# A change to a kernel

A Trainium2 kernel in raw Bass. Each change is traced through the code before it is run; then its result is given, and at the end why.

## The inputs

From the reference program:

~~~python
kernel_name = 'mk_seq_preln_d1_jaxref_r8_45c972'
~~~

The reference program's inputs, by name, type and shape:

~~~text
L0_attn_x: float32 [32, 256, 128]
L0_attn_Wq: float32 [4, 128, 128]
L0_attn_bq: float32 [4, 128]
L0_attn_Wk: float32 [4, 128, 128]
L0_attn_bk: float32 [4, 128]
L0_attn_Wv: float32 [4, 128, 128]
L0_attn_bv: float32 [4, 128]
L0_attn_Wo: float32 [4, 128, 128]
L0_attn_bo: float32 [4, 128]
L0_attn_u_bias: float32 [4, 16, 8]
L0_attn_W1: float32 [4, 512, 128]
L0_attn_b1: float32 [4, 512]
L0_attn_W2: float32 [4, 128, 512]
L0_attn_b2: float32 [4, 128]
L0_attn_ln1_w: float32 [4, 128]
L0_attn_ln1_b: float32 [4, 128]
L0_attn_ln2_w: float32 [4, 128]
L0_attn_ln2_b: float32 [4, 128]
L0_ffn_router_w: float32 [16, 128]
L0_ffn_correction_bias: float32 [16]
L0_ffn_gate_w: float32 [16, 128, 32]
L0_ffn_up_w: float32 [16, 128, 32]
L0_ffn_down_w: float32 [16, 32, 128]
L0_ffn_shared_gate_w: float32 [256, 128]
L0_ffn_shared_up_w: float32 [256, 128]
L0_ffn_shared_down_w: float32 [128, 256]
~~~

## The kernel

This version passes the check below. Parts that the changes do not touch are left out, as marked.

~~~python
from contextlib import ExitStack
import numpy as np
import concourse.bass as bass
from concourse import mybir
F32 = mybir.dt.float32
BF16 = mybir.dt.bfloat16
ALU = mybir.AluOpType
ACT = mybir.ActivationFunctionType
AX_X = mybir.AxisListType.X
B, S, D = 32, 256, 128
H, HD = 16, 8
LAYERS, DI = 4, 512
T = S // 128
N = LAYERS * B
FC = DI // 128
SCALE = HD ** -0.5
PARTS_Q = (0, 0, 0, 1, 1, 2)
PARTS_K = (0, 1, 2, 0, 1, 0)
NB = len(PARTS_Q)
ROT0 = NB * HD
MROW = 2 * NB * HD
STACK = MROW + 2
RING = 4
STEPS = 12
PR = 6
VW = 32
MASK = -1.0e30
STACK_DMAS = 3 * NB
PER = 4
E, G, EH = 16, 4, 32
HS = 256
NT = B * T
GU = E * EH + HS
HIGH, LOW = 3.0e38, -3.0e38
def wait_alone(eng, sem, value, apart):
    if not isinstance(value, int):
        eng.wait_ge(sem, value)
        eng.sem_inc(apart, 1)
    elif value > 0:
        eng.wait_ge(sem, value)
def at_least(eng, sem, value):
    if not isinstance(value, int) or value > 0:
        eng.wait_ge(sem, value)
def capped(value, most):
    return min(value, most) if isinstance(value, int) else value
def bf16_parts(x):
    import ml_dtypes
    parts = []
    for _ in range(3):
        p = x.astype(ml_dtypes.bfloat16)
        parts.append(p)
        x = x - p.astype(np.float64)
    return parts
def position_tables():
    import ml_dtypes
    inv = (1.0 / np.float32(10000.0) ** (np.arange(0, HD, 2, dtype=np.float32) / np.float32(HD))).astype(np.float64)
    angle = np.arange(S, dtype=np.float64)[:, None] * inv[None, :]
    sin, cos = np.sin(angle), np.cos(angle)
    turn = np.zeros((128, 2, T, 2 * 64), np.float32)
    for t in range(T):
        rows = slice(t * 128, t * 128 + 128)
        s64 = np.repeat(sin[rows], H, axis=1)
        c64 = np.repeat(cos[rows], H, axis=1)
        turn[:, 0, t] = np.concatenate([s64, s64], axis=1)
        turn[:, 1, t] = np.concatenate([c64, -c64], axis=1)
    key = np.concatenate([cos, sin], axis=1).T
    parts = bf16_parts(key)
    stack = np.concatenate([parts[p] for p in PARTS_K] + [np.ones((2, S), ml_dtypes.bfloat16)], axis=0)
    q, k = np.arange(128)[:, None], np.arange(128)[None, :]
    mask = np.tile(np.where(k > q, np.float32(MASK), np.float32(0)), (1, 4)).astype(ml_dtypes.bfloat16)
    return {
        "c_turn": turn.reshape(128, -1),
        "c_keys": np.ascontiguousarray(stack),
        "c_mask": np.ascontiguousarray(mask),
        "c_maskT": np.ascontiguousarray(np.tile(mask[:, 0:128].T, (1, 4))),
        "c_eye": np.eye(128, dtype=np.float32),
        "c_eyeb": np.eye(128).astype(ml_dtypes.bfloat16),
    }
def layers_program(nc, a, h_all):
    with ExitStack() as ctx:
        def sb(name, shape, dt=F32):
            return ctx.enter_context(nc.sbuf_tensor(name, shape, dt))
        def sem(name):
            return ctx.enter_context(nc.semaphore(name))
        bank = ctx.enter_context(nc.psum_tensor("bank", [128, 8, 512], F32))
        def bank16(i):
            return bank[:, i, :].bitcast(BF16)
        w_qkv = sb("w_qkv", [128, LAYERS, 3 * D])
        w_o = sb("w_o", [128, LAYERS, D])
        w_1 = sb("w_1", [128, DI])
        w_2 = sb("w_2", [128, LAYERS, FC, D])
        b_qkv = sb("b_qkv", [128, LAYERS, 3 * D])
        b_u = sb("b_u", [128, LAYERS, D])
        b_o = sb("b_o", [128, LAYERS, D])
        b_2 = sb("b_2", [128, LAYERS, D])
        ln_cols = sb("ln_cols", [128, LAYERS, 4])
        b_1 = sb("b_1", [128, LAYERS, FC])
        turn = sb("turn", [128, 2, T, D])
        mask = sb("mask", [128, 4, 128], BF16)
        maskT = sb("maskT", [128, 4, 128], BF16)
        eye = sb("eye", [128, 128])
        eyeb = sb("eyeb", [128, 128], BF16)
        expo = sb("expo", [128, 16])
        stats0 = sb("stats0", [128, PER * T, 6])
        mv0 = sb("mv0", [128, PER * T, 2])
        ve0 = sb("ve0", [128, PER * T])
        rstd0 = sb("rstd0", [128, PER * T])
        stats1 = sb("stats1", [128, T, 6])
        mv1 = sb("mv1", [128, T, 2])
        ve1 = sb("ve1", [128, T])
        rstd1 = sb("rstd1", [128, T])
        xn1 = sb("xn1", [128, T, D])
        xn1T = sb("xn1T", [128, S])
        feats = sb("feats", [128, T, 3, D])
        qu = sb("qu", [128, T, D])
        turn_s = sb("turn_s", [128, T, D])
        turn_c = sb("turn_c", [128, T, D])
        rest = sb("rest", [128, T, 3, D])
        parts = sb("parts", [128, T, 3, 3, D], BF16)
        base = sb("base", [128, 2, 3, 3, S], BF16)
        v_tok = sb("v_tok", [128, RING, T, D])
        v_pad = sb("v_pad", [128, 2, T, H, VW])
        qstack = sb("qstack", [STACK, RING, H, S], BF16)
        kstack = sb("kstack", [STACK, RING, H, S], BF16)
        negmax = sb("negmax", [128, 2, T, H])
        negparts = sb("negparts", [128, T, 2, H], BF16)
        negrows = sb("negrows", [2 * H, S], BF16)
        probs = sb("probs", [128, PR, 512])
        ctxT_raw = sb("ctxT_raw", [128, 4, S])
        rsum = sb("rsum", [128, T, H])
        ctx_tok = sb("ctx_tok", [128, T, D])
        ctxT = sb("ctxT", [128, S])
        stats2 = sb("stats2", [128, T, 6])
        mv2 = sb("mv2", [128, T, 2])
        ve2 = sb("ve2", [128, T])
        rstd2 = sb("rstd2", [128, T])
        xn2 = sb("xn2", [128, T, D])
        xn2T = sb("xn2T", [128, S])
        hidden = sb("hidden", [128, FC, S])
        x_landed = sem("x_landed")
        consts_landed = sem("consts_landed")
        keys_landed = sem("keys_landed")
        prefilled = sem("prefilled")
        zeros_filled = sem("zeros_filled")
        apart_dve, apart_pool, apart_sp = (sem(f"apart_{e}") for e in ("dve", "pool", "sp"))
        stats0_done = sem("stats0_done")
        mv0_ready = sem("mv0_ready")
        ve0_ready = sem("ve0_ready")
        rstd0_ready = sem("rstd0_ready")
        ln0_done = sem("ln0_done")
        w1_landed = sem("w1_landed")
        stats1_done = sem("stats1_done")
        mv1_ready = sem("mv1_ready")
        ve1_ready = sem("ve1_ready")
        rstd1_ready = sem("rstd1_ready")
        xn1_ready = sem("xn1_ready")
        xn1_turned = sem("xn1_turned")
        xn1T_ready = sem("xn1T_ready")
        qkv_done = sem("qkv_done")
        qk_ready = sem("qk_ready")
        v_ready = sem("v_ready")
        qu_ready = sem("qu_ready")
        turn_steps = sem("turn_steps")
# ... lines 164 to 186 left out
        bo_added = sem("bo_added")
        h1_ready = sem("h1_ready")
        stats2_done = sem("stats2_done")
        mv2_ready = sem("mv2_ready")
        ve2_ready = sem("ve2_ready")
        rstd2_ready = sem("rstd2_ready")
        xn2_ready = sem("xn2_ready")
        xn2_turned = sem("xn2_turned")
        xn2T_ready = sem("xn2T_ready")
        up_done = sem("up_done")
        gelu_done = sem("gelu_done")
        down_done = sem("down_done")
        b2_added = sem("b2_added")
        h2_ready = sem("h2_ready")
        x_tiles = a["x"].rearrange("b (t p) d -> p b t d", p=128)
        X_DMAS = B // PER
        def mod(n, m):
            return n % m
        def layer(n):
            return n // B
        CONST_DMAS = 14
        FIRST_LOOP, LAST_LOOP = 2, 31
        LAST_SLOT = N + 5
        def slots(eng, slot):
            for s in range(-1, 4 * FIRST_LOOP):
                slot(s, s % 4)
            with eng.Fori(FIRST_LOOP, LAST_LOOP) as g:
                for u in range(4):
                    slot(4 * g + u, u)
            for s in range(4 * LAST_LOOP, LAST_SLOT):
                slot(s, s % 4)
        def live(n):
            return not isinstance(n, int) or 0 <= n < N
        block = ctx.enter_context(nc.Block())
        @block.sync
        def _(sp):
            sp.dma_start(eye[:], a["c_eye"]).then_inc(consts_landed, 16)
            for c in range(X_DMAS):
                w = B // X_DMAS
                sp.dma_start(h_all[:, c * w:(c + 1) * w], x_tiles[:, c * w:(c + 1) * w]).then_inc(x_landed, 16)
            sp.dma_start(eyeb[:], a["c_eyeb"]).then_inc(consts_landed, 16)
            sp.dma_start(w_qkv[:], a["w_qkv"].rearrange("l p n -> p l n")).then_inc(consts_landed, 16)
            sp.dma_start(ln_cols[:], a["ln_cols"].rearrange("p (l c) -> p l c", l=LAYERS)).then_inc(consts_landed, 16)
            sp.dma_start(b_qkv[:], a["b_qkv"].rearrange("(o l) n -> o l n", o=1).broadcast_to([128, LAYERS, 3 * D])).then_inc(consts_landed, 16)
            sp.dma_start(b_u[:], a["u"].rearrange("(o l) n -> o l n", o=1).broadcast_to([128, LAYERS, D])).then_inc(consts_landed, 16)
            sp.dma_start(turn[:], a["c_turn"].rearrange("p (a t n) -> p a t n", a=2, t=T)).then_inc(consts_landed, 16)
            sp.dma_start(mask[:], a["c_mask"].rearrange("p (a n) -> p a n", a=4)).then_inc(consts_landed, 16)
            sp.dma_start(maskT[:], a["c_maskT"].rearrange("p (a n) -> p a n", a=4)).then_inc(consts_landed, 16)
            for r in range(RING):
                sp.dma_start(kstack[ROT0:STACK, r],
                             a["c_keys"].rearrange("p (o n) -> p o n", o=1).broadcast_to([STACK - ROT0, H, S])
                             ).then_inc(keys_landed, 16)
            sp.dma_start(b_o[:], a["bo"].rearrange("(o l) n -> o l n", o=1).broadcast_to([128, LAYERS, D])).then_inc(consts_landed, 16)
            sp.dma_start(b_2[:], a["b2"].rearrange("(o l) n -> o l n", o=1).broadcast_to([128, LAYERS, D])).then_inc(consts_landed, 16)
            sp.dma_start(w_o[:], a["w_o"].rearrange("l p n -> p l n")).then_inc(consts_landed, 16)
            sp.dma_start(b_1[:], a["b_1"].rearrange("p (l c) -> p l c", l=LAYERS)).then_inc(consts_landed, 16)
            sp.dma_start(w_2[:], a["w_2"].rearrange("l (c p) n -> p l c n", p=128)).then_inc(consts_landed, 16)
            sp.dma_start(w_1[:], a["w_1"][0]).then_inc(w1_landed, 16)
            def slot(s, u):
                n, r = s - 3, (u - 3) % RING
                if live(n):
                    wait_alone(sp, negrows_ready, n + 1, apart_sp)
                    for i in range(2):
                        sp.dma_start(qstack[MROW + i:MROW + i + 1, r], negrows[i * H:(i + 1) * H, :]
                                     ).then_inc(negrows_landed, 16)
                n, r = s - 1, (u - 1) % RING
                if live(n):
                    wait_alone(sp, base_ready, 3 * (n + 1), apart_sp)
                    wait_alone(sp, scoresT_done, STEPS * (n - 3), apart_sp)
                    for c in range(NB):
                        rows = slice(c * HD, (c + 1) * HD)
                        rot_rows = slice(ROT0 + c * HD, ROT0 + (c + 1) * HD)
                        p = r % 2
                        sp.dma_start(qstack[rows, r], base[:, p, PARTS_Q[c], 0]).then_inc(stack_landed[r], 16)
                        sp.dma_start(kstack[rows, r], base[:, p, PARTS_K[c], 1]).then_inc(stack_landed[r], 16)
                        sp.dma_start(qstack[rot_rows, r], base[:, p, PARTS_Q[c], 2]).then_inc(stack_landed[r], 16)
            def next_w1(ly):
# ... lines 264 to 269 left out
                g1 = (B * ly + 4) // 4
                with sp.Fori(g0, g1) as g:
                    for u in range(4):
                        slot(4 * g + u, u)
                slot(4 * g1, 0)
                next_w1(ly)
                for u in range(1, 4):
                    slot(4 * g1 + u, u)
                g0 = g1 + 1
            with sp.Fori(g0, LAST_LOOP) as g:
                for u in range(4):
                    slot(4 * g + u, u)
            for s in range(4 * LAST_LOOP, LAST_SLOT):
                slot(s, s % 4)
        @block.tensor
        def _(pe):
            def f1(n):
                pe.wait_ge(xn1_ready, 2 * (n + 1))
                at_least(pe, base_ready, 3 * n)
                for t in range(T):
                    last = pe.transpose(bank[:, 5, t * 128:(t + 1) * 128], xn1[:, t], eye[:])
                last.then_inc(xn1_turned, 1)
            def f2(n, t):
                b = 5 + t
                pe.wait_ge(xn1T_ready, n + 1)
                if t == 1:
                    at_least(pe, negrows_ready, n - 2)
                pe.matmul(bank[:, b, 0:3 * D], xn1T[:, t * 128:(t + 1) * 128], w_qkv[:, layer(n)],
                          start=True, stop=True).then_inc(qkv_done, 1)
            def f3(n, j):
                b = 5 + j % 2
                need = (1, 3, 4)[j]
                pe.wait_ge(qk_split, 4 * n + need)
                pe.wait_ge(rot_split, 4 * n + need)
                if j == 0:
                    pe.wait_ge(v_ready, 2 * n + 1)
                if j == 1:
                    pe.wait_ge(v_ready, 2 * n + 2)
                    at_least(pe, gelu_done, FC * (n - 4))
                if j == 2:
                    pe.wait_ge(base_ready, 3 * n + 1)
                o = bank16(b)[:, 0:3 * S].rearrange("p (s t c) -> p s t c", s=3, t=T)
                for src in range(3):
                    for t in range(T):
                        last = pe.transpose(o[:, src, t], parts[:, t, j, src], eyeb[:])
                last.then_inc(parts_turned, 1)
            def m_bank(n, u, k):
# ... lines 317 to 321 left out
                if k < 4:
                    pe.matmul(bank[:, b, :], eyeb[:], mask[:], start=True, stop=True)
                    for i in range(4):
                        hd = 4 * k + i
                        last = pe.matmul(bank[:, b, i * 128:(i + 1) * 128], qstack[0:MROW, r, hd, 0:128],
                                         kstack[0:MROW, r, hd, 0:128], start=False, stop=True,
                                         skip_group_check=True)
                else:
                    two = bank[:, b, :].rearrange("p (h k) -> p h k", h=2)
                    pe.matmul(two[:, :, 128:256], eyeb[:], mask[:, 0:2], start=True, stop=True)
                    for i in range(2):
                        hd = 2 * (k - 4) + i
                        last = pe.matmul(two[:, i], qstack[0:MROW, r, hd, 128:256], kstack[0:MROW, r, hd, :],
                                         start=False, stop=True, skip_group_check=True)
                last.then_inc(scores_done, 1)
            def m1(n):
# ... lines 338 to 341 left out
                for t in range(T):
                    last = pe.transpose(bank16(6)[0:2 * H, t * 128:(t + 1) * 128],
                                        negparts[:, t].rearrange("p a h -> p (a h)"), eyeb[:])
                last.then_inc(neg_turned, 1)
            def a_bank(n, u, k):
# ... lines 347 to 350 left out
                b = 2 + k % 2
                grp, kind = k // 3, k % 3
                if kind < 2:
                    two = bank[:, b, :].rearrange("p (h q) -> p h q", h=2)
                    pe.matmul(two[:, :, 0:128], eyeb[:], maskT[:, 0:2], start=True, stop=True)
                    for i in range(2):
                        hd = 4 * grp + 2 * kind + i
                        last = pe.matmul(two[:, i], kstack[:, r, hd, 0:128], qstack[:, r, hd, :],
                                         start=False, stop=True, skip_group_check=True)
                else:
                    pe.matmul(bank[:, b, :], eyeb[:], maskT[:], start=True, stop=True)
                    for i in range(4):
                        hd = 4 * grp + i
                        last = pe.matmul(bank[:, b, i * 128:(i + 1) * 128], kstack[:, r, hd, 128:256],
                                         qstack[:, r, hd, 128:256], start=False, stop=True, skip_group_check=True)
                last.then_inc(scoresT_done, 1)
            def pv(n, u, grp):
                pe.wait_ge(exp_done, STEPS * n + 3 * grp + 3)
                if grp == 0:
                    pe.wait_ge(vpad_ready, n + 1)
                if grp % 2 == 0:
                    at_least(pe, context_out, 2 * n + grp // 2)
                v = u % 2
                c0 = (grp % 2) * S
                for i in range(4):
                    hd = 4 * grp + i
                    p0 = probs[:, (3 * grp + i // 2) % PR, (i % 2) * S:(i % 2 + 1) * S]
                    pe.matmul(bank[32 * i:32 * i + VW, 4, c0:c0 + S], v_pad[:, v, 0, hd], p0,
                              start=True, stop=True, skip_group_check=True)
                for i in range(4):
                    hd = 4 * grp + i
                    p1 = probs[:, (3 * grp + 2) % PR, i * 128:(i + 1) * 128]
                    last = pe.matmul(bank[32 * i:32 * i + VW, 4, c0 + 128:c0 + S], v_pad[:, v, 1, hd], p1,
                                     start=False, stop=True, skip_group_check=True)
                last.then_inc(context_done, 1)
            def b1(n, t):
                if t == 0:
                    pe.wait_ge(context_out, 2 * (n + 1))
                    at_least(pe, h2_ready, n)
                else:
                    pe.wait_ge(ctx_ready, 2 * n + 1)
                for grp in range(4):
                    last = pe.transpose(bank[:, 7, grp * 128:(grp + 1) * 128],
                                        ctxT_raw[:, grp, t * 128:(t + 1) * 128], eye[:])
                last.then_inc(context_turned, 1)
            def b2(n):
                pe.wait_ge(ctx_ready, 2 * (n + 1))
                for t in range(T):
                    last = pe.transpose(bank[:, 7, t * 128:(t + 1) * 128], ctx_tok[:, t], eye[:])
                last.then_inc(ctx_turned, 1)
            def b3(n):
                pe.wait_ge(ctxT_ready, n + 1)
                for t in range(T):
                    last = pe.matmul(bank[:, 7, t * 128:(t + 1) * 128], ctxT[:, t * 128:(t + 1) * 128],
                                     w_o[:, layer(n)], start=True, stop=True)
                last.then_inc(proj_done, 1)
            def b4(n):
                pe.wait_ge(xn2_ready, 2 * (n + 1))
                for t in range(T):
                    last = pe.transpose(bank[:, 7, t * 128:(t + 1) * 128], xn2[:, t], eye[:])
                last.then_inc(xn2_turned, 1)
            def b5(n, half):
                if half == 0:
                    pe.wait_ge(xn2T_ready, n + 1)
                    pe.wait_ge(w1_landed, 16 * (layer(n) + 1))
                else:
                    pe.wait_ge(v_ready, capped(2 * (n + 6), 2 * N))
                    pe.wait_ge(negrows_ready, capped(n + 3, N))
                b = 7 - half
                for i in range(2):
                    c = 2 * half + i
                    last = pe.matmul(bank[:, b, i * S:(i + 1) * S], w_1[:, c * 128:(c + 1) * 128], xn2T[:],
                                     start=True, stop=True)
                last.then_inc(up_done, 1)
            def b6(n):
                pe.wait_ge(gelu_done, FC * (n + 1))
                for t in range(T):
                    for c in range(FC):
                        last = pe.matmul(bank[:, 7, t * 128:(t + 1) * 128], hidden[:, c, t * 128:(t + 1) * 128],
                                         w_2[:, layer(n), c], start=(c == 0), stop=(c == FC - 1))
                last.then_inc(down_done, 1)
            pe.wait_ge(consts_landed, 16 * CONST_DMAS)
            pe.wait_ge(keys_landed, 16 * RING)
            pe.wait_ge(prefilled, 2)
            def slot(s, u):
                for k in range(STEPS):
                    if live(s - 2):
                        m_bank(s - 2, u - 2, k)
                    if k < 4 and live(s - 4):
                        a_bank(s - 4, u - 4, k + 8)
                    if k >= 4 and live(s - 3):
                        a_bank(s - 3, u - 3, k - 4)
                    if k == 9 and live(s - 3):
                        pv(s - 3, u - 3, 0)
                    if k in (0, 3, 6) and live(s - 4):
                        pv(s - 4, u - 4, 1 + k // 3)
                    if k == 0 and live(s):
                        f1(s)
                    if k == 1 and live(s - 3):
                        m1(s - 3)
                    if k in (2, 3) and live(s):
                        f2(s, k - 2)
                    if k == 2 and live(s - 5):
                        b4(s - 5)
                    if k == 3 and live(s - 5):
                        b5(s - 5, 0)
                    if k == 4 and live(s - 5):
                        b5(s - 5, 1)
                    if k == 7 and live(s - 5):
                        b6(s - 5)
                    if k in (8, 9) and live(s - 4):
                        b1(s - 4, k - 8)
                    if k == 10 and live(s - 4):
                        b2(s - 4)
                    if k == 11 and live(s - 4):
                        b3(s - 4)
                    if k in (8, 9, 10) and live(s):
                        f3(s, k - 8)
            slots(pe, slot)
        @block.scalar
        def _(act):
            def exp_bank(n, k):
                act.wait_ge(scoresT_done, STEPS * n + k + 1)
                at_least(act, context_done, 4 * n + (k - PR) // 3 + 1)
                act.activation(probs[:, k % PR], bank[:, 2 + k % 2, :], ACT.Exp, scale=SCALE).then_inc(exp_done, 1)
            def xn1T_out(n):
                act.wait_ge(xn1_turned, n + 1)
                at_least(act, qkv_done, 2 * n)
                act.activation(xn1T[:], bank[:, 5, 0:S], ACT.Identity, scale=ln_cols[:, layer(n), 0:1],
                               bias=ln_cols[:, layer(n), 1:2]).then_inc(xn1T_ready, 1)
            def xn2T_out(n):
                act.wait_ge(xn2_turned, n + 1)
                at_least(act, up_done, 2 * n)
                act.activation(xn2T[:], bank[:, 7, 0:S], ACT.Identity, scale=ln_cols[:, layer(n), 2:3],
                               bias=ln_cols[:, layer(n), 3:4]).then_inc(xn2T_ready, 1)
            def parts_out(n, u, j):
                act.wait_ge(parts_turned, 3 * n + j + 1)
                if j == 0 and not (isinstance(n, int) and n < 2):
                    act.wait_ge(stack_landed[(u - 2) % RING], 16 * STACK_DMAS * ((n - 2) // RING + 1))
                act.copy(base[:, u % 2, j].rearrange("p s c -> p (s c)"), bank16(5 + j % 2)[:, 0:3 * S]
                         ).then_inc(base_ready, 1)
            def context_copy(n, half):
                act.wait_ge(context_done, 4 * n + 2 * half + 2)
                at_least(act, context_turned, 2 * n)
                act.copy(ctxT_raw[:, 2 * half:2 * half + 2].rearrange("p g c -> p (g c)"), bank[:, 4, :]
                         ).then_inc(context_out, 1)
            def ctxT_out(n):
                act.wait_ge(ctx_turned, n + 1)
                at_least(act, proj_done, n)
                act.copy(ctxT[:], bank[:, 7, 0:S]).then_inc(ctxT_ready, 1)
            def gelu(n):
                for c in range(FC):
                    act.wait_ge(up_done, 2 * n + c // 2 + 1)
                    if c == 0:
                        at_least(act, down_done, n)
                    act.activation(hidden[:, c], bank[:, 7 - c // 2, (c % 2) * S:(c % 2 + 1) * S], ACT.Gelu,
                                   bias=b_1[:, layer(n), c:c + 1]).then_inc(gelu_done, 1)
            act.wait_ge(consts_landed, 16 * CONST_DMAS)
            def slot(s, u):
                for k in range(STEPS):
                    if k < 4 and live(s - 4):
                        exp_bank(s - 4, k + 8)
                    if k >= 4 and live(s - 3):
                        exp_bank(s - 3, k - 4)
                    if k == 0 and live(s):
                        xn1T_out(s)
                    if k == 1 and live(s - 4):
                        context_copy(s - 4, 0)
                    if k == 7 and live(s - 4):
                        context_copy(s - 4, 1)
                    if k == 2 and live(s - 5):
                        xn2T_out(s - 5)
                    if k == 5 and live(s - 5):
                        gelu(s - 5)
                    if k == 10 and live(s - 4):
                        ctxT_out(s - 4)
                    if k in (8, 9, 10) and live(s):
                        parts_out(s, u, k - 8)
            slots(act, slot)
        @block.vector
        def _(dve):
            dve.memset(expo[:], -0.5).then_inc(prefilled, 1)
            dve.wait_ge(x_landed, 16 * X_DMAS)
            with dve.Fori(0, B // PER) as c:
                for i in range(PER * T):
                    last = dve.bn_stats(stats0[:, i], h_all[:, c * PER + i // T, i % T])
                last.then_inc(stats0_done, 1)
                wait_alone(dve, stats0_done, c + 1, apart_dve)
                for i in range(PER * T):
                    last = dve.bn_aggr(mv0[:, i], stats0[:, i])
                last.then_inc(mv0_ready, 1)
                dve.wait_ge(rstd0_ready, c + 1)
                for i in range(PER * T):
                    tile = h_all[:, c * PER + i // T, i % T]
                    last = dve.tensor_scalar(tile, tile, mv0[:, i, 0:1], rstd0[:, i:i + 1], ALU.subtract, ALU.mult)
                last.then_inc(ln0_done, 1)
            dve.wait_ge(ln0_done, B // PER)
            def norm_stats(stats, mv, stats_sem, mv_sem, n):
                b = mod(n, B)
                for t in range(T):
                    last = dve.bn_stats(stats[:, t], h_all[:, b, t])
                last.then_inc(stats_sem, 1)
                wait_alone(dve, stats_sem, n + 1, apart_dve)
# ... lines 554 to 563 left out
            def stats_1(n):
                norm_stats(stats1, mv1, stats1_done, mv1_ready, n)
            def apply_1(n):
                norm_apply(xn1, mv1, rstd1, rstd1_ready, xn1_turned, xn1_ready, n)
            def stats_2(n):
                wait_alone(dve, h1_ready, n + 1, apart_dve)
                norm_stats(stats2, mv2, stats2_done, mv2_ready, n)
            def apply_2(n):
                norm_apply(xn2, mv2, rstd2, rstd2_ready, xn2_turned, xn2_ready, n)
            def qkv_out(n, u, t):
                dve.wait_ge(qkv_done, 2 * n + t + 1)
# ... lines 575 to 580 left out
            def split(n, lo, hi, split_sem):
                x, r = feats[:, :, lo:hi], rest[:, :, lo:hi]
                p = [parts[:, :, j, lo:hi] for j in range(3)]
                if lo == 0:
                    dve.wait_ge(qk_ready, 2 * (n + 1))
# ... lines 586 to 613 left out
            def divide(n, t):
# ... lines 615 to 618 left out
                at_least(dve, ctx_turned, n)
                dve.tensor_tensor(ctx_tok[:, t].rearrange("p (h w) -> p h w", w=HD), v[:, :, 0:HD],
                                  rsum[:, t].unsqueeze(2).broadcast_to([128, H, HD]), ALU.mult
                                  ).then_inc(ctx_ready, 1)
            def resid_1(n):
# ... lines 624 to 628 left out
            def resid_2(n):
# ... lines 630 to 633 left out
                dve.tensor_tensor(h, bank[:, 7, 0:S], h, ALU.add).then_inc(h2_ready, 1)
            dve.wait_ge(consts_landed, 16 * CONST_DMAS)
            def slot(s, u):
                if live(s - 3):
                    neg_parts(s - 3, u - 3)
                for k in range(STEPS):
                    if live(s - 2):
                        max_bank(s - 2, u - 2, k)
                    if k == 1 and live(s - 5):
                        apply_2(s - 5)
                    if k == 1 and live(s - 3):
                        negrows_out(s - 3)
                    if k in (2, 3) and live(s):
                        qkv_out(s, u, k - 2)
                    if k == 4 and live(s):
                        split(s, 0, 2, qk_split)
                    if k == 5 and live(s + 1):
                        stats_1(s + 1)
                    if k == 7 and live(s):
                        dve.wait_ge(rot_ready, s + 1)
                        split(s, 2, 3, rot_split)
                    if k == 7 and live(s - 5):
                        resid_2(s - 5)
                    if k in (8, 9) and live(s - 4):
                        divide(s - 4, k - 8)
                    if k == 10 and live(s + 1):
                        apply_1(s + 1)
                    if k == 11 and live(s - 4):
                        resid_1(s - 4)
                        stats_2(s - 4)
            slots(dve, slot)
        @block.gpsimd
        def _(pool):
            pool.memset(v_pad[:], 0.0).then_inc(zeros_filled, 1)
            pool.wait_ge(zeros_filled, 1)
            pool.memset(v_pad[:, :, :, :, HD:HD + 1], 1.0).then_inc(prefilled, 1)
            pool.wait_ge(prefilled, 2)
            with pool.Fori(0, B // PER) as c:
                wait_alone(pool, mv0_ready, c + 1, apart_pool)
                pool.tensor_scalar(ve0[:], mv0[:, :, 1], 1e-5, None, ALU.add).then_inc(ve0_ready, 1)
                pool.wait_ge(ve0_ready, c + 1)
                pool.tensor_tensor(rstd0[:], ve0[:], expo[:, 0:PER * T], ALU.pow).then_inc(rstd0_ready, 1)
            pool.wait_ge(consts_landed, 16 * CONST_DMAS)
            def power(ve, mv, rstd, mv_sem, ve_sem, rstd_sem, n):
                wait_alone(pool, mv_sem, n + 1, apart_pool)
                pool.tensor_scalar(ve[:], mv[:, :, 1], 1e-6, None, ALU.add).then_inc(ve_sem, 1)
                pool.wait_ge(ve_sem, n + 1)
                pool.tensor_tensor(rstd[:], ve[:], expo[:, 0:T], ALU.pow).then_inc(rstd_sem, 1)
            def turned(n):
                pool.wait_ge(qk_ready, 2 * (n + 1))
                pool.tensor_tensor(qu[:], feats[:, :, 0], b_u[:, layer(n)].unsqueeze(1).broadcast_to([128, T, D]),
                                   ALU.add).then_inc(qu_ready, 1)
                pool.wait_ge(qu_ready, n + 1)
                hf = D // 2
                pool.tensor_tensor(turn_s[:], qu[:], turn[:, 0], ALU.mult)
                pool.tensor_tensor(turn_c[:, :, 0:hf], qu[:, :, hf:D], turn[:, 1, :, 0:hf], ALU.mult)
                pool.tensor_tensor(turn_c[:, :, hf:D], qu[:, :, 0:hf], turn[:, 1, :, hf:D], ALU.mult
                                   ).then_inc(turn_steps, 1)
                pool.wait_ge(turn_steps, n + 1)
                at_least(pool, rot_split, 4 * n)
                pool.tensor_tensor(feats[:, :, 2], turn_s[:], turn_c[:], ALU.add).then_inc(rot_ready, 1)
            def v_padded(n, u):
                pool.wait_ge(v_ready, 2 * (n + 1))
                wait_alone(pool, context_done, 4 * (n - 1), apart_pool)
                pool.tensor_copy(v_pad[:, u % 2, :, :, 0:HD],
                                 v_tok[:, u % RING].rearrange("p t (h w) -> p t h w", w=HD)
                                 ).then_inc(vpad_ready, 1)
            def add_row(n, rows, read_sem, value, added_sem):
                pool.wait_ge(read_sem, value)
                h = h_all[:, mod(n, B)]
                pool.tensor_tensor(h, h, rows[:, layer(n)].unsqueeze(1).broadcast_to([128, T, D]), ALU.add
                                   ).then_inc(added_sem, 1)
            def slot(s, u):
                for k in range(STEPS):
                    if k == 0 and live(s - 5):
                        power(ve2, mv2, rstd2, mv2_ready, ve2_ready, rstd2_ready, s - 5)
                    if k == 2 and live(s - 5):
                        add_row(s - 5, b_2, xn2_ready, 2 * (s - 4), b2_added)
                    if k == 3 and live(s):
                        turned(s)
                    if k == 6 and live(s + 1):
                        power(ve1, mv1, rstd1, mv1_ready, ve1_ready, rstd1_ready, s + 1)
                    if k == 8 and live(s - 2):
                        v_padded(s - 2, u - 2)
                    if k == 9 and live(s - 4):
                        add_row(s - 4, b_o, xn1_ready, 2 * (s - 3), bo_added)
            slots(pool, slot)
def experts_program(nc, a, h_all, out):
    with ExitStack() as ctx:
        def sb(name, shape, dt=F32):
            return ctx.enter_context(nc.sbuf_tensor(name, shape, dt))
        def sem(name):
            return ctx.enter_context(nc.semaphore(name))
        bank = ctx.enter_context(nc.psum_tensor("ebank", [128, 8, 512], F32))
# ... lines 728 to 730 left out
        bias_rows = sb("bias_rows", [128, E])
        eye = sb("eeye", [128, 128])
        expo = sb("eexpo", [128, 1])
        XR = 4
# ... lines 735 to 764 left out
        ot = sb("ot", [128, XR, D])
        weights_landed = sem("weights_landed")
        apart_dve, apart_pool, apart_sp = (sem(f"eapart_{e}") for e in ("dve", "pool", "sp"))
        xin_landed = [sem(f"xin_landed{i}") for i in range(XR)]
# ... lines 769 to 790 left out
        out_landed = [sem(f"out_landed{i}") for i in range(XR)]
        h_tiles = h_all[:].rearrange("p b t d -> p (b t) d")
        x_tiles = a["x"].rearrange("b (t p) d -> (b t) p d", p=128)
        out_tiles = out.rearrange("b (t p) d -> (b t) p d", p=128)
        WEIGHT_DMAS = 5
        ROUTE = 17
        FIRST, LAST = 2, 15
        def live(n):
            return not isinstance(n, int) or 0 <= n < NT
        def slots(eng, slot):
            for s in range(-2, 4 * FIRST):
                slot(s, s % 4)
            with eng.Fori(FIRST, LAST) as g:
                for u in range(4):
                    slot(4 * g + u, u)
            for s in range(4 * LAST, NT + 1):
                slot(s, s % 4)
        block = ctx.enter_context(nc.Block())
        @block.sync
        def _(sp):
            sp.dma_start(eye[:], a["c_eye"]).then_inc(weights_landed, 16)
            def load(n, u):
                if live(n):
                    r = u % XR
                    wait_alone(sp, x1_ready, n - XR + 1, apart_sp)
                    sp.dma_start(xin[:, r], x_tiles[n]).then_inc(xin_landed[r], 16)
            load(0, 0)
            load(1, 1)
            sp.dma_start(w_router[:], a["router"]).then_inc(weights_landed, 16)
            sp.dma_start(bias_rows[:], a["correction"].rearrange("(o e) -> o e", o=1).broadcast_to([128, E])
                         ).then_inc(weights_landed, 16)
            sp.dma_start(w_in[:], a["w_in"]).then_inc(weights_landed, 16)
            sp.dma_start(w_down[:], a["w_down"].rearrange("(c p) n -> p c n", p=128)).then_inc(weights_landed, 16)
            def slot(s, u):
                if not (isinstance(s, int) and s < -2):
                    load(s + 4, u + 4)
                if live(s - 1):
                    r = (u - 1) % XR
                    wait_alone(sp, out_ready, s, apart_sp)
                    sp.dma_start(out_tiles[s - 1], ot[:, r]).then_inc(out_landed[r], 16)
            slots(sp, slot)
            for r in range(XR):
                sp.wait_ge(out_landed[r], 16 * (NT // XR))
        @block.tensor
        def _(pe):
            pe.wait_ge(weights_landed, 16 * WEIGHT_DMAS)
            def x_turn(n):
                pe.wait_ge(xn_ready, n + 1)
                at_least(pe, score_ready, n)
                pe.transpose(bank[:, 6, 0:128], xn[:], eye[:]).then_inc(xn_turned, 1)
            def router(n, u):
                pe.wait_ge(xT_ready, n + 1)
                pe.matmul(bank[:, 6, 0:E], xT[:, u % 2], w_router[:], start=True, stop=True
                          ).then_inc(logits_done, 1)
            def product(n, u, i):
                if i == 0:
                    at_least(pe, act_ready, n - 1)
                last = pe.matmul(bank[:, 3 * (u % 2) + i, :], xT[:, u % 2], w_in[:, i * 512:(i + 1) * 512],
                                 start=True, stop=True)
                if i == 2:
                    last.then_inc(in_done, 1)
            def h_turn(n, u, half):
                if half == 0:
                    pe.wait_ge(hw_ready, n + 1)
                    pe.wait_ge(act_ready, n + 1)
                    at_least(pe, out_ready, n)
                else:
                    pe.wait_ge(hT_ready, 2 * n + 1)
                for i in range(3):
                    c = 3 * half + i
                    src = hw[:, u % 2, c * 128:(c + 1) * 128] if c < E * EH // 128 else \
                        act_all[:, u % 2, c * 128:(c + 1) * 128]
                    last = pe.transpose(bank[:, 7, i * 128:(i + 1) * 128], src, eye[:])
                last.then_inc(h_turned, 1)
            def down(n):
                pe.wait_ge(hT_ready, 2 * (n + 1))
                for c in range(GU // 128):
                    last = pe.matmul(bank[:, 7, 0:D], hT[:, c], w_down[:, c], start=(c == 0),
                                     stop=(c == GU // 128 - 1))
                last.then_inc(down_done, 1)
            def slot(s, u):
                if live(s + 1):
                    x_turn(s + 1)
                if live(s - 1):
                    h_turn(s - 1, u - 1, 0)
                if live(s):
                    product(s, u, 0)
                if live(s - 1):
                    h_turn(s - 1, u - 1, 1)
                if live(s + 1):
                    router(s + 1, u + 1)
                if live(s):
                    product(s, u, 1)
                    product(s, u, 2)
                if live(s - 1):
                    down(s - 1)
            slots(pe, slot)
        @block.scalar
        def _(act):
            def slot(s, u):
                n = s + 1
                if live(n):
                    act.wait_ge(xn_turned, n + 1)
                    at_least(act, in_done, n - 1)
                    act.copy(xT[:, (u + 1) % 2], bank[:, 6, 0:128]).then_inc(xT_ready, 1)
                n = s - 1
                if live(n):
                    for half in range(2):
                        act.wait_ge(h_turned, 2 * n + half + 1)
                        if half == 0:
                            at_least(act, down_done, n)
                        act.copy(hT[:, 3 * half:3 * half + 3].rearrange("p c n -> p (c n)"), bank[:, 7, 0:384]
                                 ).then_inc(hT_ready, 1)
                n = s + 1
                if live(n):
                    act.wait_ge(logits_done, n + 1)
                    at_least(act, combine_ready, n - 1)
                    act.activation(score[:, (u + 1) % 2], bank[:, 6, 0:E], ACT.Sigmoid).then_inc(score_ready, 1)
                if live(s):
                    act.wait_ge(in_done, s + 1)
                    at_least(act, gated_ready, s - 1)
                    b = 3 * (u % 2)
                    act.activation(gate_sig[:, u % 2], bank[:, b:b + 3].rearrange("p b c -> p (b c)")[:, 0:GU],
                                   ACT.Sigmoid).then_inc(sig_ready, 1)
            slots(act, slot)
        @block.vector
        def _(dve):
# ... lines 918 to 923 left out
            dve.wait_ge(filled, 1)
            dve.wait_ge(weights_landed, 16 * WEIGHT_DMAS)
            def residual(n, u):
                r = u % XR
# ... lines 928 to 938 left out
            def routing(n, u):
# ... lines 940 to 960 left out
                link(dve.tensor_tensor(cand[:, 0:E].rearrange("p (g k) -> p g k", g=G),
                                       sb16[:].rearrange("p (g k) -> p g k", g=G),
                                       pen[:].unsqueeze(2).broadcast_to([128, G, E // G]), ALU.add))
                link(dve.max(ctop[:], cand[:, 0:E]))
                link(dve.tensor_copy(crep[:, 0:4], ctop[:, 0:4]))
# ... lines 966 to 988 left out
            def slot(s, u):
                if live(s + 2):
                    residual(s + 2, u + 2)
                if live(s + 1):
                    routing(s + 1, u + 1)
                if live(s + 2):
                    norm(s + 2)
                if live(s):
                    gating(s, u)
                if live(s - 1):
                    result(s - 1, u - 1)
            slots(dve, slot)
        @block.gpsimd
        def _(pool):
            pool.wait_ge(filled, 1)
            def slot(s, u):
                n = s + 2
                if live(n):
                    wait_alone(pool, mv_ready, n + 1, apart_pool)
                    pool.tensor_scalar(ve[:], mv[:, 1:2], 1e-5, None, ALU.add).then_inc(ve_ready, 1)
                    pool.wait_ge(ve_ready, n + 1)
                    pool.tensor_tensor(rstd[:], ve[:], expo[:], ALU.pow).then_inc(rstd_ready, 1)
                if live(s):
                    pool.wait_ge(combine_ready, s + 1)
                    pool.wait_ge(act_ready, s + 1)
                    at_least(pool, h_turned, 2 * (s - 1))
                    pool.tensor_tensor(hw[:, u % 2].rearrange("p (e h) -> p e h", e=E),
                                       act_all[:, u % 2, 0:E * EH].rearrange("p (e h) -> p e h", e=E),
                                       combine[:, u % 2].unsqueeze(2).broadcast_to([128, E, EH]), ALU.mult
                                       ).then_inc(hw_ready, 1)
            slots(pool, slot)
def kernel(**inputs):
    import concourse.bacc as bacc
    from concourse.bass_utils import run_bass_kernel_spmd
    def i(name):
        return np.asarray(inputs[name])
    def feature_major(w):
        return w.reshape(LAYERS, H, HD, D).transpose(0, 2, 1, 3).reshape(LAYERS, D, D)
    def feature_major_row(b):
        return b.reshape(LAYERS, H, HD).transpose(0, 2, 1).reshape(LAYERS, D)
    arrays = {
        "x": i("L0_attn_x"),
        "w_qkv": np.concatenate([feature_major(i("L0_attn_Wq")), feature_major(i("L0_attn_Wk")), i("L0_attn_Wv")],
                                axis=1).transpose(0, 2, 1),
        "b_qkv": np.concatenate([feature_major_row(i("L0_attn_bq")), feature_major_row(i("L0_attn_bk")),
                                 i("L0_attn_bv")], axis=1),
        "u": feature_major_row(i("L0_attn_u_bias")),
        "w_o": i("L0_attn_Wo").transpose(0, 2, 1),
        "bo": i("L0_attn_bo"),
        "w_1": i("L0_attn_W1").transpose(0, 2, 1),
        "b_1": i("L0_attn_b1").reshape(LAYERS * FC, 128).T,
        "w_2": i("L0_attn_W2").transpose(0, 2, 1),
        "b2": i("L0_attn_b2"),
        "ln_cols": np.stack([i("L0_attn_ln1_w"), i("L0_attn_ln1_b"), i("L0_attn_ln2_w"), i("L0_attn_ln2_b")],
                            axis=1).reshape(LAYERS * 4, D).T,
        "router": i("L0_ffn_router_w").T,
        "correction": i("L0_ffn_correction_bias"),
        "w_in": np.concatenate([i("L0_ffn_gate_w").transpose(1, 0, 2).reshape(D, E * EH),
                                i("L0_ffn_shared_gate_w").T,
                                i("L0_ffn_up_w").transpose(1, 0, 2).reshape(D, E * EH),
                                i("L0_ffn_shared_up_w").T], axis=1),
        "w_down": np.concatenate([i("L0_ffn_down_w").reshape(E * EH, D), i("L0_ffn_shared_down_w").T], axis=0),
    }
    arrays.update(position_tables())
    arrays = {f"in_{name}": np.ascontiguousarray(x) for name, x in arrays.items()}
    nc = bacc.Bacc("TRN2", target_bir_lowering=False, num_devices=1)
    a = {name[3:]: nc.dram_tensor(name, x.shape, mybir.dt.from_np(x.dtype), kind="ExternalInput").ap()
         for name, x in arrays.items()}
    out = nc.dram_tensor("out", (B, S, D), F32, kind="ExternalOutput").ap()
    with nc.sbuf_tensor("h_all", [128, B, T, D], F32) as h_all:
        layers_program(nc, a, h_all)
        experts_program(nc, a, h_all, out)
    r = run_bass_kernel_spmd(nc, [arrays], core_ids=[0])
    return r.results[0]["out"]
~~~

## The check

Each version is built for the chip and then run in the instruction-level simulator with its race detector on. The run must end, and the outputs must be finite and agree with the reference within bounds. A version can fail by a data race, a semaphore race, a deadlock, NaN or inf, wrong values, a read of memory that it has not written, or a refusal by the build. The simulator fills memory that was never written with NaN and refuses most reads of bytes that still belong to an earlier tile.

## Change 1, to the kernel above

~~~diff
--- before.py
+++ after.py
@@ -44,38 +44,31 @@
 def capped(value, most):
     return min(value, most) if isinstance(value, int) else value
 def bf16_parts(x):
-    import ml_dtypes
     parts = []
     for _ in range(3):
-        p = x.astype(ml_dtypes.bfloat16)
+        bits = x.astype(np.float32).view(np.uint32).astype(np.uint64)
+        bits = (bits + 0x7FFF + ((bits >> 16) & 1)) & 0xFFFF0000
+        p = bits.astype(np.uint32).view(np.float32)
         parts.append(p)
         x = x - p.astype(np.float64)
     return parts
 def position_tables():
-    import ml_dtypes
     inv = (1.0 / np.float32(10000.0) ** (np.arange(0, HD, 2, dtype=np.float32) / np.float32(HD))).astype(np.float64)
     angle = np.arange(S, dtype=np.float64)[:, None] * inv[None, :]
     sin, cos = np.sin(angle), np.cos(angle)
-    turn = np.zeros((128, 2, T, 2 * 64), np.float32)
+    turn = np.zeros((128, 2, T, D), np.float32)
     for t in range(T):
         rows = slice(t * 128, t * 128 + 128)
         s64 = np.repeat(sin[rows], H, axis=1)
         c64 = np.repeat(cos[rows], H, axis=1)
         turn[:, 0, t] = np.concatenate([s64, s64], axis=1)
         turn[:, 1, t] = np.concatenate([c64, -c64], axis=1)
-    key = np.concatenate([cos, sin], axis=1).T
-    parts = bf16_parts(key)
-    stack = np.concatenate([parts[p] for p in PARTS_K] + [np.ones((2, S), ml_dtypes.bfloat16)], axis=0)
+    parts = bf16_parts(np.ascontiguousarray(np.concatenate([cos, sin], axis=1).T))
+    keys = np.concatenate([parts[p] for p in PARTS_K] + [np.ones((2, S), np.float32)], axis=0)
     q, k = np.arange(128)[:, None], np.arange(128)[None, :]
-    mask = np.tile(np.where(k > q, np.float32(MASK), np.float32(0)), (1, 4)).astype(ml_dtypes.bfloat16)
-    return {
-        "c_turn": turn.reshape(128, -1),
-        "c_keys": np.ascontiguousarray(stack),
-        "c_mask": np.ascontiguousarray(mask),
-        "c_maskT": np.ascontiguousarray(np.tile(mask[:, 0:128].T, (1, 4))),
-        "c_eye": np.eye(128, dtype=np.float32),
-        "c_eyeb": np.eye(128).astype(ml_dtypes.bfloat16),
-    }
+    mask = np.where(k > q, np.float32(MASK), np.float32(0))
+    squares = np.concatenate([np.eye(128, dtype=np.float32), mask, mask.T], axis=1)
+    return {"c_turn": turn.reshape(128, -1), "c_keys": keys, "c_squares": squares}
 def layers_program(nc, a, h_all):
     with ExitStack() as ctx:
         def sb(name, shape, dt=F32):
@@ -98,8 +91,11 @@
         turn = sb("turn", [128, 2, T, D])
         mask = sb("mask", [128, 4, 128], BF16)
         maskT = sb("maskT", [128, 4, 128], BF16)
-        eye = sb("eye", [128, 128])
+        squares = sb("squares", [128, 3, 128])
+        eye = squares[:, 0]
         eyeb = sb("eyeb", [128, 128], BF16)
+        keys_f = sb("keys_f", [STACK - ROT0, S])
+        keys_b = sb("keys_b", [STACK - ROT0, S], BF16)
         expo = sb("expo", [128, 16])
         stats0 = sb("stats0", [128, PER * T, 6])
         mv0 = sb("mv0", [128, PER * T, 2])
@@ -140,6 +136,8 @@
         x_landed = sem("x_landed")
         consts_landed = sem("consts_landed")
         keys_landed = sem("keys_landed")
+        squares_landed = sem("squares_landed")
+        consts_cast = sem("consts_cast")
         prefilled = sem("prefilled")
         zeros_filled = sem("zeros_filled")
         apart_dve, apart_pool, apart_sp = (sem(f"apart_{e}") for e in ("dve", "pool", "sp"))
@@ -204,7 +202,7 @@
             return n % m
         def layer(n):
             return n // B
-        CONST_DMAS = 14
+        CONST_DMAS = 10
         FIRST_LOOP, LAST_LOOP = 2, 31
         LAST_SLOT = N + 5
         def slots(eng, slot):
@@ -220,21 +218,19 @@
         block = ctx.enter_context(nc.Block())
         @block.sync
         def _(sp):
-            sp.dma_start(eye[:], a["c_eye"]).then_inc(consts_landed, 16)
+            sp.dma_start(squares[:], a["c_squares"].rearrange("p (a n) -> p a n", a=3)).then_inc(squares_landed, 16)
+            sp.dma_start(keys_f[:], a["c_keys"]).then_inc(squares_landed, 16)
             for c in range(X_DMAS):
                 w = B // X_DMAS
                 sp.dma_start(h_all[:, c * w:(c + 1) * w], x_tiles[:, c * w:(c + 1) * w]).then_inc(x_landed, 16)
-            sp.dma_start(eyeb[:], a["c_eyeb"]).then_inc(consts_landed, 16)
             sp.dma_start(w_qkv[:], a["w_qkv"].rearrange("l p n -> p l n")).then_inc(consts_landed, 16)
             sp.dma_start(ln_cols[:], a["ln_cols"].rearrange("p (l c) -> p l c", l=LAYERS)).then_inc(consts_landed, 16)
             sp.dma_start(b_qkv[:], a["b_qkv"].rearrange("(o l) n -> o l n", o=1).broadcast_to([128, LAYERS, 3 * D])).then_inc(consts_landed, 16)
             sp.dma_start(b_u[:], a["u"].rearrange("(o l) n -> o l n", o=1).broadcast_to([128, LAYERS, D])).then_inc(consts_landed, 16)
             sp.dma_start(turn[:], a["c_turn"].rearrange("p (a t n) -> p a t n", a=2, t=T)).then_inc(consts_landed, 16)
-            sp.dma_start(mask[:], a["c_mask"].rearrange("p (a n) -> p a n", a=4)).then_inc(consts_landed, 16)
-            sp.dma_start(maskT[:], a["c_maskT"].rearrange("p (a n) -> p a n", a=4)).then_inc(consts_landed, 16)
+            sp.wait_ge(consts_cast, 4)
             for r in range(RING):
-                sp.dma_start(kstack[ROT0:STACK, r],
-                             a["c_keys"].rearrange("p (o n) -> p o n", o=1).broadcast_to([STACK - ROT0, H, S])
+                sp.dma_start(kstack[ROT0:STACK, r], keys_b[:].unsqueeze(1).broadcast_to([STACK - ROT0, H, S])
                              ).then_inc(keys_landed, 16)
             sp.dma_start(b_o[:], a["bo"].rearrange("(o l) n -> o l n", o=1).broadcast_to([128, LAYERS, D])).then_inc(consts_landed, 16)
             sp.dma_start(b_2[:], a["b2"].rearrange("(o l) n -> o l n", o=1).broadcast_to([128, LAYERS, D])).then_inc(consts_landed, 16)
@@ -287,7 +283,7 @@
                 pe.wait_ge(xn1_ready, 2 * (n + 1))
                 at_least(pe, base_ready, 3 * n)
                 for t in range(T):
-                    last = pe.transpose(bank[:, 5, t * 128:(t + 1) * 128], xn1[:, t], eye[:])
+                    last = pe.transpose(bank[:, 5, t * 128:(t + 1) * 128], xn1[:, t], eye)
                 last.then_inc(xn1_turned, 1)
             def f2(n, t):
                 b = 5 + t
@@ -391,12 +387,12 @@
                     pe.wait_ge(ctx_ready, 2 * n + 1)
                 for grp in range(4):
                     last = pe.transpose(bank[:, 7, grp * 128:(grp + 1) * 128],
-                                        ctxT_raw[:, grp, t * 128:(t + 1) * 128], eye[:])
+                                        ctxT_raw[:, grp, t * 128:(t + 1) * 128], eye)
                 last.then_inc(context_turned, 1)
             def b2(n):
                 pe.wait_ge(ctx_ready, 2 * (n + 1))
                 for t in range(T):
-                    last = pe.transpose(bank[:, 7, t * 128:(t + 1) * 128], ctx_tok[:, t], eye[:])
+                    last = pe.transpose(bank[:, 7, t * 128:(t + 1) * 128], ctx_tok[:, t], eye)
                 last.then_inc(ctx_turned, 1)
             def b3(n):
                 pe.wait_ge(ctxT_ready, n + 1)
@@ -407,7 +403,7 @@
             def b4(n):
                 pe.wait_ge(xn2_ready, 2 * (n + 1))
                 for t in range(T):
-                    last = pe.transpose(bank[:, 7, t * 128:(t + 1) * 128], xn2[:, t], eye[:])
+                    last = pe.transpose(bank[:, 7, t * 128:(t + 1) * 128], xn2[:, t], eye)
                 last.then_inc(xn2_turned, 1)
             def b5(n, half):
                 if half == 0:
@@ -431,6 +427,7 @@
                 last.then_inc(down_done, 1)
             pe.wait_ge(consts_landed, 16 * CONST_DMAS)
             pe.wait_ge(keys_landed, 16 * RING)
+            pe.wait_ge(consts_cast, 4)
             pe.wait_ge(prefilled, 2)
             def slot(s, u):
                 for k in range(STEPS):
@@ -530,6 +527,11 @@
         @block.vector
         def _(dve):
             dve.memset(expo[:], -0.5).then_inc(prefilled, 1)
+            dve.wait_ge(squares_landed, 32)
+            dve.tensor_copy(keys_b[:], keys_f[:]).then_inc(consts_cast, 1)
+            dve.tensor_copy(eyeb[:], eye).then_inc(consts_cast, 1)
+            dve.tensor_copy(mask[:], squares[:, 1:2].broadcast_to([128, 4, 128])).then_inc(consts_cast, 1)
+            dve.tensor_copy(maskT[:], squares[:, 2:3].broadcast_to([128, 4, 128])).then_inc(consts_cast, 1)
             dve.wait_ge(x_landed, 16 * X_DMAS)
             with dve.Fori(0, B // PER) as c:
                 for i in range(PER * T):
@@ -808,7 +810,7 @@
         block = ctx.enter_context(nc.Block())
         @block.sync
         def _(sp):
-            sp.dma_start(eye[:], a["c_eye"]).then_inc(weights_landed, 16)
+            sp.dma_start(eye[:], a["c_squares"][:, 0:128]).then_inc(weights_landed, 16)
             def load(n, u):
                 if live(n):
                     r = u % XR
~~~

### Trace

1. Hunks in order.
   - `bf16_parts`: rounds by integer bit work and returns float32 arrays.
   - `position_tables`: `turn` is sized with `D`. Keys become float32. The eye, the mask and the transposed mask are joined into `c_squares`; `c_keys` stays; `c_eye`, `c_eyeb`, `c_mask` and `c_maskT` go.
   - Buffers: `eye` becomes `squares[:, 0]`; `squares`, `keys_f` and `keys_b` are new.
   - Semaphores: `squares_landed` and `consts_cast` are new.
   - `CONST_DMAS` goes from 14 to 10.
   - SP: two early loads on `squares_landed`; four loads go; a wait on `consts_cast`; the ring fill reads `keys_b` in SBUF.
   - PE: `eye[:]` becomes `eye` in f1, b1, b2 and b4; a wait on `consts_cast` is added.
   - DVE: one wait and four casts.
   - Experts: `eye` loads from `a["c_squares"][:, 0:128]`.

2. Host rounding. `bits` is uint64, so adding 0x7FFF plus the low kept bit cannot wrap, and the mask 0xFFFF0000 keeps sign, exponent and 7 mantissa bits. For 1.0, bits 0x3F800000 + 0x7FFF + 0 = 0x3F807FFF, masked to 0x3F800000. A negative value carries its sign in bit 31, so rounding acts on the magnitude. `x - p.astype(np.float64)` keeps the residual in float64 for the next part. Does the first conversion to float32 harm the split? A double rounding could move one part by a unit in a tie, but the next part then takes up the difference. Each result is exactly bf16-representable, so the later cast of `keys_f` loses nothing.

3. Host shapes. cos and sin are [256, 4] each; joined and transposed they give [8, 256]. Six picks by `PARTS_K` give 48 rows, plus two of ones gives 50. `ROT0 = 48`, `MROW = 96`, `STACK = 98`, so `keys_f` has 98 - 48 = 50 rows of 256: equal. The ones stay on stack rows 96 and 97. `turn` had last size 2 * 64 = 128 = D. `squares` on the host is [128, 384], and `a=3` splits it into three blocks of 128: eye, mask, mask.T.

4. The masks. Before, `mask` was the [128,128] square tiled four times, and `c_maskT` was its first 128 columns transposed and tiled four times. Now `squares[:, 1:2].broadcast_to([128, 4, 128])` reads a [128,1,128] view with a zero step over four blocks, into `mask[:]` of [128,4,128]; block 2 does the same for `maskT`. Are the two the right way round? Index 1 is `mask`, index 2 is `mask.T`, matching the destinations. -1e30 rounded to bf16 is still a huge finite number, and zero is exact.

5. `consts_landed` count. Remaining increments: w_qkv, ln_cols, b_qkv, b_u, turn, b_o, b_2, w_o, b_1, w_2. That is 10, so 160 is both the sum and the awaited value for PE, ACT, DVE and Pool. Removed were eye, eyeb, mask and maskT: 14 - 4. A wait for 160 can be met only when all ten have landed.

6. `squares_landed` takes 16 from `squares` and 16 from `keys_f`. Could `dve.wait_ge(squares_landed, 32)` be met with one load incomplete? The Trainium skill's DMA page warns that two DMAs sharing a semaphore make partial values meaningless. Here 32 is the sum of both with nothing more to come, so it means that both landed.

7. Start-up cycle. SP issues the squares, the keys and the eight x loads, then five constants, then holds at `sp.wait_ge(consts_cast, 4)`. DVE needs the memset, then 32 on `squares_landed`, whose loads SP issued before its wait. The four casts raise `consts_cast` to 4 before DVE reaches `x_landed` or `consts_landed`. SP then goes on to the ring fill and the remaining constants. Does any DVE instruction ahead of the casts need something SP issues later? Only the memset of `expo` and the wait on 32 stand ahead; no cycle. Pool's `prefilled` of 2 still gets its DVE share from that memset.

8. First reads by PE. `eyeb`, `mask` and `maskT` are written by DVE with increments attached to the casts; PE waits `consts_cast` at 4, the full sum, so no partial set can satisfy it. `eye` now lies in `squares`, and no PE wait names `squares_landed`. Is the f1 transpose at slot -1 or 0 ordered after that load? The path is load, `squares_landed` 32, DVE wait, cast completion, `consts_cast` 4, PE wait. f1 comes after the PE preamble, so the chain orders it. After that `squares` is only read.

9. Ring fill. `keys_b[:].unsqueeze(1).broadcast_to([50, H, S])` is [50,16,256] bf16 from SBUF, with partitions in the leading dimension and a zero step in the second. The destination `kstack[48:98, r]` is [50,16,256] bf16. The dtypes agree, so no cast is asked of an SP queue, which the DMA page of the Trainium skill would forbid; it permits a repeated source. The descriptor count is about 50 * 16 over ten engines, far below 65,535. The read of `keys_b` follows the SP wait. PE still waits `keys_landed` at 64. The slot DMAs write `kstack` rows 0 to 47 only, so rows 48 to 97 remain as filled.

10. DVE neighbours. The four casts write four different tensors and read only DMA-loaded ones, so none depends on the one before. Each has one SBUF input, starting at partition 0, and an SBUF bf16 output; a converting copy is an ordinary VectorE use. They contend with Pool's memsets at most for the shared port, which is delay only. `eye` is an AP of [128,128] with unit inner step, valid as a copy source and as the fp32 identity of a PE transpose.

11. Space. Listed bytes per partition before the change, `h_all` of 32768 included: the two stacks 65536, probs 12288, base 9216, w_2 and v_pad 8192 each, w_qkv and b_qkv 6144 each, and the rest bring it to 197536. Growth is 1024 for `squares` over `eye`, 1024 for `keys_f` and 512 for `keys_b`: 200096. About 208 KiB is usable, so about 12 KiB remain.

12. Experts. `a["c_squares"][:, 0:128]` is [128,128] with a row pitch of 384, and columns 0 to 127 hold the identity. `weights_landed` still counts eye, router, bias, w_in and w_down: five. The experts' own `eye` is the tensor `eeye`, so its `eye[:]` uses stand. No printed line still names a removed array.

13. Partly omitted helpers such as `m_bank` and `a_bank` show their reads of the masks after the PE preamble; their hidden lines are not guessed at. The riskiest new access is PE's read of `eye` inside `squares`, and it closes by `pe.wait_ge(consts_cast, 4)` behind `dve.wait_ge(squares_landed, 32)`. Nothing traced stays open; the forecast is a pass.

Verdict before the run: it passes the check (chance of passing: 94 in 100).

### Result

The version passed the check.

## Why change 1 passed

A near version deadlocked:

~~~text
DeadlockException: Deadlock detected!
simulate(): machine quiescent with 17 timeline(s) still parked — deadlock:
  core 0 I-1209: parked on SemWait { wait: SyncWait { sync_type: semaphore, id: 101, ant_name: Some("consts_landed"), wait_mode: sem_ge_imm, wait_value: Some(176), wait_reg: None }, receive_overhead_ns: 12 }
  core 0 I-5381: parked on SemWait { wait: SyncWait { sync_type: semaphore, id: 101, ant_name: Some("consts_landed"), wait_mode: sem_ge_imm, wait_value: Some(176), wait_reg: None }, receive_overhead_ns: 4 }
[cut]
~~~

From that version to this one:

~~~diff
--- before.py
+++ after.py
@@ -203,5 +203,5 @@
         def layer(n):
             return n // B
-        CONST_DMAS = 11
+        CONST_DMAS = 10
         FIRST_LOOP, LAST_LOOP = 2, 31
         LAST_SLOT = N + 5
~~~

The easiest thing to break was the number of constant loads. The change removes four increments of `consts_landed` (eye, `eyeb`, `mask`, `maskT`). The new loads of `squares` and `keys_f` increment `squares_landed` instead.

SP is left with ten loads on `consts_landed`: `w_qkv`, `ln_cols`, `b_qkv`, `b_u`, `turn`, `b_o`, `b_2`, `w_o`, `b_1`, `w_2`. At 16 each the sum is 160. `CONST_DMAS = 10` makes every `wait_ge(consts_landed, 16 * CONST_DMAS)` ask for exactly 160, so the wait can end, and it ends only when all ten have landed.

The near version differs in that line alone, with `CONST_DMAS = 11`. Its message shows I-1209 and I-5381 parked on `consts_landed` with `wait_value: Some(176)`, which is 16 * 11. No eleventh load exists, so the semaphore stops at 160. The message does not name the engines; the printed waits on this value stand on PE, ACT, DVE and Pool.

The rule comes from the code and the message: a greater-or-equal wait whose value exceeds all increments never ends.

The other new order also holds: `squares_landed` reaches 32, then the casts, then `consts_cast` reaches 4, which SP and PE await.

On a chip. No chip run of this version is shown, and a pass in the simulator leaves that open.

The trace in hindsight. The forecast was right. Step 5 decided it: it listed the ten remaining loads, reached 160 and matched it to the awaited value, the count that the near version gets wrong. Recounted: 50 key rows, 32 on `squares_landed`, 64 on `keys_landed`, ten engines for 50 partitions, 197536 bytes growing to 200096. Step 13 called the PE read of `eye` the riskiest access; the near version broke the load count instead, which step 5 had closed. The pass settles, in the simulator, the legality of the zero-step casts and of the SBUF-to-SBUF ring fill, and the host rounding. Step 13 left the hidden parts of `m_bank` and `a_bank` open; no verdict rested on them.

To carry over. When a change removes loads or moves them to another semaphore, list the increments still made on the old semaphore and compare their sum with the constant in its waits: one load too many in the constant parks every waiter.
